# A change to a kernel

A Trainium2 kernel in raw Bass. Each change is traced through the code before it is run; then its result is given, and at the end why.

## The inputs

From the reference program:

~~~python
kernel_name = 'mk_adj_preln_d4_adj_256_5be0ea'
~~~

The reference program's inputs, by name, type and shape:

~~~text
x: float32 [4096, 256]
adj: int32 [4096, 4096]
L0_gnn_W: float32 [256, 256]
L0_gnn_a: float32 [4, 128]
L1_gnn_W: float32 [256, 256]
L1_gnn_a: float32 [512, 1]
L2_gnn_weights: float32 [4, 256, 64]
L2_gnn_biases: float32 [4, 64]
L2_gnn_phis: float32 [4, 128, 1]
L3_gnn_Wq: float32 [256, 256]
L3_gnn_bq: float32 [256]
L3_gnn_Wk: float32 [256, 256]
L3_gnn_bk: float32 [256]
L3_gnn_Wv: float32 [256, 256]
L3_gnn_bv: float32 [256]
~~~

## The kernel

This version passes the check below. Parts that the changes do not touch are left out, as marked.

~~~python
import concourse.bass as bass
from concourse import mybir
from contextlib import ExitStack
F32 = mybir.dt.float32
BF16 = mybir.dt.bfloat16
FP8 = mybir.dt.float8e4
I32 = mybir.dt.int32
I16 = mybir.dt.int16
ALU = mybir.AluOpType
ACT = mybir.ActivationFunctionType
AX = mybir.AxisListType.X
P = 128
N = 4096
D = 256
T = N // P
SLOTS = 24
KT = 10
EC = KT * P
FW = 1296
EPS = 1e-5
SEG = -1e38
# ... lines 22 to 27 stand in the diff
class Layer:
    def __init__(self, n, heads, slope, big):
        self.n, self.heads, self.slope, self.big = n, heads, slope, big
        self.hd = D // heads
        self.cols = 2 * D if n == 3 else D + heads
        self.row = D + heads + SLOTS // 2 if n == 0 else self.cols
LAYERS = [Layer(0, 4, 0.2, 1e30), Layer(1, 1, 0.01, 9e15), Layer(2, 4, 0.2, 1e9), Layer(3, 4, None, None)]
class Sem:
    def __init__(self, handle):
        self.h, self.n = handle, 0
class Queues:
    def __init__(self):
        self.q = {e: [] for e in ENGINES}
    def put(self, eng, fn, *waits, sem=None, by=1):
        self.q[eng].append((fn, waits, sem, by))
        if sem is not None:
            sem.n += by
            return sem, sem.n
    def emit(self, eng, e, i=None, per=None):
        seen = {}
        for fn, waits, sem, by in self.q[eng]:
# ... lines 49 to 60 left out
            if sem is not None:
                ins.then_inc(sem.h, by)
def wide(ap, axis, n):
    a = ap.unsqueeze(axis)
    shape = list(a.shape)
    shape[axis] = n
    return a.to_broadcast(shape)
def last_of(*instructions):
    return instructions[-1]
class Dense:
    def __init__(self, nc, ctx, io, sems):
        self.nc, self.io, self.sems = nc, io, sems
        self.phases = []
        sb = lambda n, s, d=F32: ctx.enter_context(nc.sbuf_tensor("d_" + n, s, d))
# ... lines 75 to 80 left out
        self.cols = sb("cols", [P, N])
        self.v = sb("v", [P, T, D])
        self.kt = sb("kt", [P, 2, N])
        self.ident = sb("ident", [P, P])
        self.one = sb("one", [1, P])
        self.rowid = sb("rowid", [P, 1])
        self.wx = sb("wx", [P, 2, 3 * D])
        self.bx = sb("bx", [1, 3 * D])
# ... lines 89 to 91 left out
        self.hT = sb("hT", [P, 2, P])
        self.pr = sb("pr", [P, 3 * D])
        self.qT = sb("qT", [P, 2, P])
        self.y = sb("y", [P, D])
        self.st = sb("st", [P, 16])
        self.s = sb("s", [P, 4])
        self.xd = [io["x"]] + [dr(f"x{n}", [N, D]) for n in range(1, 4)] + [io["out"]]
        self.vd, self.hd = dr("vd", [N, D]), dr("hd", [N, D])
# ... lines 100 to 102 left out
    def begin(self):
        self.Q, self.at, self.before = Queues(), None, {s: s.n for s in self.sems.values()}
    def step(self, eng, fn, dma=False):
        self.at = self.Q.put(eng, fn, self.at, sem=self.sems["dma" if dma else eng], by=16 if dma else 1)
    def end(self, n):
        per = {s: s.n - self.before[s] for s in self.before}
# ... lines 109 to 115 left out
        for Q, n, per, final in self.phases:
# ... lines 117 to 125 left out
    def load(self, out, src):
        self.step("scalar", lambda e, i=None: e.dma_start(out, src(i) if callable(src) else src,
                                                       allow_slow_non_contiguous=True), dma=True)
    def store(self, dst, src):
        self.step("scalar", lambda e, i=None: e.dma_start(dst(i) if callable(dst) else dst, src,
                                                       allow_slow_non_contiguous=True), dma=True)
    def rows(self, dram):
        return lambda i: dram[bass.ds(i * P, P), :]
    def weights(self, L):
        io, wx, ab, bx = self.io, self.wx, self.ab, self.bx
        H, hd = L.heads, L.hd
        load_weights(L, io, wx, ab, bx, self.load)
        if L.n == 3:
            return
        for s in (1, 0):
            dst = D + (H if s == 0 else 0)
            self.step("vector", lambda e, i=None, s=s: e.tensor_tensor(
                self.c16[:, 0:2 * D].rearrange("p (k n) -> p k n", k=2), wx[:, :, 0:D],
                wide(ab[:, s, :], 1, 2), ALU.mult))
            self.step("vector", lambda e, i=None, dst=dst: e.tensor_reduce(
                wx[:, :, dst:dst + H], self.c16[:, 0:2 * D].rearrange("p (k h d) -> p k h d", k=2, h=H), AX, ALU.add))
            if L.n == 2:
                self.step("vector", lambda e, i=None, s=s: e.tensor_tensor(
                    self.c16[0:1, 0:D], bx[0:1, 0:D], ab[0:1, s, :], ALU.mult))
                self.step("vector", lambda e, i=None, dst=dst: e.tensor_reduce(
                    bx[0:1, dst:dst + H], self.c16[0:1, 0:D].rearrange("p (h d) -> p h d", h=H), AX, ALU.add))
    def prologue(self, L, ps):
        st, x, h, pr = self.st, self.x, self.h, self.pr
        H = L.heads
# ... lines 155 to 166 left out
        cols = 3 * D if L.n == 3 else D + 2 * H
# ... lines 168 to 193 left out
    def attend(self, L, ps):
        H, hd = L.heads, L.hd
        c16, a16, mk, st, y, x = self.c16, self.a16, self.mk, self.st, self.y, self.x
# ... lines 197 to 202 left out
        V = lambda fn: self.step("vector", fn)
# ... lines 204 to 274 left out
        for L in LAYERS:
# ... lines 276 to 301 left out
class Sparse:
    def __init__(self, nc, ctx, io, ps):
        self.nc, self.io, self.ps = nc, io, ps
        self.Q = Queues()
        sem = lambda n: Sem(ctx.enter_context(nc.semaphore("s_" + n)))
        self.sv, self.ss, self.sp, self.sg = sem("v"), sem("s"), sem("p"), sem("g")
        self.s_adj = [sem(f"adj{n}") for n in range(3)]
        self.s_x = [sem(f"x{n}") for n in range(8)]
        self.s_w = sem("w")
        self.s_lst, self.s_sym = sem("lst"), sem("sym")
        self.s_flag = sem("flag")
        self.s_seg = sem("seg")
        self.s_d0 = [sem("d00"), sem("d01")]
        self.s_tab = [sem("tab0"), sem("tab1")]
        self.s_qst = [sem("qs0"), sem("qs1")]
        self.s_qld = [sem("ql0"), sem("ql1")]
        self.s_gat = [sem("gat0"), sem("gat1")]
        self.s_out = sem("out")
        dr = lambda n, s, d=F32: nc.dram_tensor("s_" + n, s, d).ap()
        self.flag_d, self.sym_d = dr("flag", [1, 1], I32), dr("sym", [1, 1], I32)
        self.seg_d = dr("segments", [T, FW], BF16)
        self.tab_d = [dr(f"tab{L.n}", [N, L.row]) for L in LAYERS]
        self.q_d = dr("q", [N, 3 * D], BF16)
# ... lines 325 to 331 stand in the diff
        self.lst = ji[:].rearrange("p (t s) -> p t s", t=T)
        self.irel, self.idx = (ji[:, T * KT * n:T * KT * (n + 1)].rearrange("p (t k) -> p t k", t=T) for n in range(2))
        self.idx = self.idx.bitcast(I32)
        self.wx, self.bx = sb("wx", [P, 2, 3 * D + 8]), sb("bx", [1, 3 * D + 8])
        self.tb = sb("tb", [P, 4 * 264])
        self.hb = sb("hb", [P, 2, D])
        self.hT = sb("hT", [P, 2, 2, P])
        self.stat = sb("stat", [P, 64])
        self.si = [sb(f"si{n}", [P, T, 4], BF16) for n in range(3)]
        self.sr = sb("sr", [P, 16])
        self.tmp = sb("tmp", [P, 2, 512])
        self.qs = sb("qs", [P, 2, 3 * D], BF16)
        with ExitStack() as own:
            s2 = lambda n, s, d=F32: sb(n, s, d, own)
            self.adj, self.ks = s2("adj", [P, 3, N], I32), s2("ks", [P, 2, N], I32)
            self.key, self.junk = s2("key", [P, N], I32), s2("junk", [P, N], mybir.dt.uint8)
            self.deg = s2("deg", [P, T])
            early = self.qs[:].rearrange("p b n -> p (b n)").bitcast(F32)
            self.cand = early[:, 0:256].rearrange("p (c n) -> p c n", c=2)
            self.cand2 = early[:, 256:384]
            self.lst16 = early[:, 0:T * SLOTS // 2]
            self.met = self.qs[:].rearrange("p b n -> p (b n)")[:, 0:40 * SLOTS]
# ... lines 354 to 369 stand in the diff
            self.sc, self.sc2 = s2("sc", [P, 160]), s2("sc2", [P, 192])
            self.y = s2("y", [P, D])
            self.em = s2("em", [P, D])
            self.rc = s2("rc", [P, 2, 4])
            self.own, self.hit = s2("own", [P, 2, 40]), s2("hit", [P, 40])
            self.missed = s2("missed", [P, 16])
            self.qr = s2("qr", [P, D])
    def V(self, fn, *w):
        return self.Q.put("vector", fn, *w, (self.sv, self.sv.n - 1), sem=self.sv)
    def S_(self, fn, *w):
        return self.Q.put("scalar", fn, *w, (self.ss, self.ss.n - 1), sem=self.ss)
    def PE(self, fn, *w):
# ... lines 382 to 389 stand in the diff
        ident, ones, iota1 = self.ident, self.ones, self.iota1
        a = self.G(lambda e: e.memset(ident[:], 0.0))
        self.t_ident = self.G(lambda e: e.affine_select(
            out=ident[:], in_=ident[:], compare_op=ALU.not_equal, fill=1.0, base=0, pattern=[[-1, P]],
            channel_multiplier=1), a)
        self.t_ones = self.G(lambda e: e.memset(ones[:], 1.0))
# ... lines 396 to 401 stand in the diff
                                     self.io["x"].rearrange("(t p) d -> p t d", p=P)[:, 4 * g:4 * g + 4, :]))
    def weights(self, L, *free):
        wx, bx, tmp = self.wx, self.bx, self.tmp
        ab = tmp[:, 0, :].rearrange("p (s n) -> p s n", s=2)
        prod = tmp[:, 1, :].rearrange("p (k n) -> p k n", k=2)
        H = L.heads
        w = []
        load_weights(L, self.io, wx, ab, bx, lambda out, src: w.append(self.dma(self.s_w, out, src, *free)))
        t = w[-1]
        if L.n != 3:
            for s in (1, 0):
                dst = D + (H if s == 0 else 0)
                a = self.V(lambda e, s=s: e.tensor_tensor(prod, wx[:, :, 0:D], wide(ab[:, s, :], 1, 2), ALU.mult), t)
                t = self.V(lambda e, dst=dst: e.tensor_reduce(
                    wx[:, :, dst:dst + H], prod.rearrange("p k (h d) -> p k h d", h=H), AX, ALU.add), a)
                if L.n == 2:
                    a = self.V(lambda e, s=s: e.tensor_tensor(prod[0:1, 0, :], bx[0:1, 0:D], ab[0:1, s, :], ALU.mult), t)
                    t = self.V(lambda e, dst=dst: e.tensor_reduce(
                        bx[0:1, dst:dst + H], prod[0:1, 0, :].rearrange("p (h d) -> p h d", h=H), AX, ALU.add), a)
        self.t_w = t
    def find(self, filler):
        adj, ks, key = self.adj, self.ks, self.key
# ... lines 424 to 453 left out
        for _ in chain:
            pass
        self.t_deg = dg
    def bound(self, loads):
        wx, bx, io = self.wx, self.bx, self.io
# ... lines 459 to 464 left out
        V, S_ = self.V, self.S_
# ... lines 466 to 488 left out
    def decide(self):
        lst, deg, sm, ps = self.lst, self.deg, self.small, self.ps
        a = self.V(lambda e: e.tensor_copy(self.lst16.bitcast(I16).rearrange("p (t s) -> p t s", t=T), lst), self.t_lst)
        self.t_lst16 = self.dma(self.s_lst, self.tab_d[0].rearrange("(t p) d -> p t d", p=P)[:, :, D + 4:D + 4 + SLOTS // 2],
                                self.lst16.rearrange("p (t s) -> p t s", t=T), a)
# ... lines 494 to 499 left out
        V = self.V
# ... lines 501 to 511 left out
        d = V(lambda e: e.tensor_tensor(sm[:, 3, :], sm[:, 3, :], sm[:, 2, :], ALU.add), d, b)
        d = V(lambda e: e.reduce_sum(self.stat[:, 63:64], sm[:, 3, :], AX), d)
        d = V(lambda e: e.tensor_tensor(self.stat[0:1, 63:64], self.stat[0:1, 63:64], self.stat[0:1, 61:62], ALU.add),
              d, self.t_bound)
        p = self.PE(lambda e: e.matmul(self.bank(0, 64, 1)[0:1, :], self.stat[:, 63:64], self.ones[:, 0:1], start=True,
                                       stop=True), d, self.t_off)
        self.flag = self.adj[0:1, 1, 0:1]
        f = V(lambda e: e.tensor_scalar(self.flag, self.bank(0, 64, 1)[0:1, :], float(3 * N + 1), None, ALU.is_equal), p)
        self.t_flag = self.dma(self.s_flag, self.flag_d, self.flag, f)
# ... lines 521 to 527 stand in the diff
            e.iota(self.i24[:], [[1, SLOTS]], base=0, channel_multiplier=0, allow_small_or_imprecise_dtypes=True),
            e.iota(rl[:, :, 25:26], [[0, T]], base=1, channel_multiplier=1, allow_small_or_imprecise_dtypes=True)))
        self.t_own = self.G(lambda e: e.iota(self.own[:, 0, :].rearrange("p (t k) -> p t k", t=4), [[P, 4], [0, KT]], base=0,
                                             channel_multiplier=0, allow_small_or_imprecise_dtypes=True), self.t_flag)
        t_end = V(lambda e: e.tensor_tensor(sm[:, 6, :], sm[:, 5, :], self.deg[:], ALU.add), self.t_off)
        t_beg = V(lambda e: e.tensor_scalar(sm[:, 7, :], sm[:, 5, :], -1.0, 0.5, ALU.mult, ALU.add), t_end)
        V(lambda e: e.tensor_copy(rl[:, :, 0:SLOTS], lst[:]), t_c)
        a = V(lambda e: e.tensor_copy(rl[:, :, 24:25], sm[:, 5, :].unsqueeze(2)))
        a = V(lambda e: e.tensor_copy(rh[0][:], rl[:]), a)
# ... lines 537 to 548 stand in the diff
                t = 4 * g + j
                def rows(e, t=t, j=j, h=h):
                    for k in range(KT):
                        for s in range(2):
                            m = e.matmul(self.bank(4 * h + j, 26 * k, 26), ST[:, t, P * k:P * k + P], rh[s][:, t, :],
                                         start=(s == 0), stop=(s == 1))
                    return m
                pe = self.PE(rows, st[t], t_rh, used[h])
            B = ps[:, 2048 * h:2048 * h + 2048].rearrange("p (j n) -> p j n", j=4)[:, :, 0:260].rearrange(
                "p j (k s) -> p j k s", k=KT)
            kk4 = self.kk[:].rearrange("p (j k) -> p j k", j=4)
            eq4 = self.eq[:].rearrange("p (j k) s -> p j k s", j=4)
            a = V(lambda e, B=B, kk4=kk4: e.tensor_tensor(kk4, wide(self.eix[:], 1, 4), B[:, :, :, 24], ALU.subtract), pe)
            b = V(lambda e, B=B, g=g: e.tensor_copy(self.irel[:, 4 * g:4 * g + 4, :], B[:, :, :, 25]))
            a = V(lambda e: e.tensor_tensor(self.eq[:], wide(self.i24[:], 1, 40), wide(self.kk[:], 2, SLOTS),
                                            ALU.is_equal), a)
            a = V(lambda e, B=B, eq4=eq4: e.tensor_tensor(eq4, eq4, B[:, :, :, 0:24], ALU.mult), a)
            used[h] = a
# ... lines 567 to 586 stand in the diff
        H = L.heads
        cols = D + 2 * H
        mv = st[:, 24:32].rearrange("p (j s) -> p j s", j=4)
        f = self.free
        for j in range(m):
            a = V(lambda e, j=j: e.bn_stats(st[:, 6 * j:6 * j + 6], xs[:, q0 + j, :]), *w, f.get("mv"))
            if j % 2:
                yield
        for j in range(m):
            a2 = V(lambda e, j=j: e.bn_aggr(mv[:, j, :], st[:, 6 * j:6 * j + 6]), a)
        yield
        a = V(lambda e: e.tensor_scalar(st[:, 32:32 + m], mv[:, 0:m, 1], EPS, None, ALU.add), a2)
        a = S_(lambda e: e.activation(st[:, 36:36 + m], st[:, 32:32 + m], ACT.Sqrt), a)
        yield
        a = V(lambda e: e.reciprocal(st[:, 40:40 + m], st[:, 36:36 + m]), a)
        yield
        a = V(lambda e: e.scalar_tensor_tensor(st[:, 44:44 + m], mv[:, 0:m, 0], -1.0, st[:, 40:40 + m], ALU.mult, ALU.mult), a,
              f.get("nmr"))
# ... lines 605 to 677 stand in the diff
        a = V(lambda e: e.tensor_copy(si[0][:, sl, 0:H], src), s1, *[f.get("si")])
        yield
        a = V(lambda e: e.tensor_tensor(r, src, si[0][:, sl, 0:H], ALU.subtract), a)
        yield
        a = V(lambda e: e.tensor_copy(si[1][:, sl, 0:H], r), a)
        yield
        a = V(lambda e: e.tensor_tensor(si[2][:, sl, 0:H], r, si[1][:, sl, 0:H], ALU.subtract), a)
        f["tb"] = d
        f["tbv"] = a
        self.t_si = a
        self.t_tab = [d]
        yield
    def gather(self, L, n, t0, G):
        b = n % 2
        W = L.row
        gb = self.gb[:, b, :]
        first = n < 2
        for c in range(G * KT):
            t, k = t0 + c // KT, c % KT
            last = self.free.get(("gb", b, c // KT)) if k == 0 else None
# ... lines 698 to 704 stand in the diff
                         wide(self.seg_d[t0:t0 + G, 512 * half:512 * half + HW], 1, H), self.t_seg,
                         self.free.get(f"d0{b}"))
        return tok, d
    def scores(self, L, n, t0, G, tok):
        V, S_, PE, ps = self.V, self.S_, self.PE, self.ps
        b, H = n % 2, L.heads
        GH = G * H
        f = self.free
        got, d0t = tok
        W = L.row
        g4 = self.gb[:, b, 0:G * KT * W].rearrange("p (t k w) -> p t k w", t=G, k=KT)
# ... lines 716 to 719 left out
        pv = g4[:, :, :, pcol].rearrange("p t k h -> p k t h")
        if L.n == 3:
            for t in range(G):
                for c in range(5):
                    bk = (0, 6)[c % 2]
                    def expand(e, t=t, c=c, bk=bk):
                        for i in range(2):
                            k = 2 * c + i
                            for s in range(3):
# ... lines 729 to 740 stand in the diff
                    yield
                self.query(t0 + t + 2, pe)
            for s in range(2):
                c = S_(lambda e, s=s: e.activation(twice[:, :, s, :], raw[:, 4 * s:4 * s + HC, :], ACT.Copy), a,
# ... lines 745 to 751 stand in the diff
                        o = k * GH + t * H
                        for s in range(3):
# ... lines 754 to 764 stand in the diff
                                                            raw[:, 4 * s:4 * s + HC, :], ALU.mult, ALU.max), a,
                      f.get("twice"))
            f["sc"] = a
        pc = ps[0:2 * GH, 1024:1024 + HE]
        def turn(e):
# ... lines 770 to 776 stand in the diff
        a = V(lambda e: e.tensor_tensor_scan(F, d0[:, 0:HE], pc, SEG, ALU.add, ALU.max), pe, d0t, f.get("F"))
        yield
        a = V(lambda e: e.tensor_tensor_scan(F[:, ::-1], d0[:, HE:0:-1], F[:, ::-1], SEG, ALU.add, ALU.max), a)
# ... lines 780 to 793 stand in the diff
        if L.n == 1:
            V(lambda e: e.memset(pv, 1.0))
            pd = self.pw[:, 0:KT * G].rearrange("p (k t h) -> p k t h", k=KT, t=G)
# ... lines 797 to 803 stand in the diff
        V = self.V
        m = KT * G
        g16 = self.gb[:, n % 2, 0:m * LAYERS[0].row].bitcast(I16).rearrange("p (c w) -> p c w", c=m)
        theirs = g16[:, :, 2 * (D + 4):2 * (D + 4) + SLOTS]
        met = self.met[:, 0:m * SLOTS].rearrange("p (c s) -> p c s", c=m)
        irel = self.irel[:, t0:t0 + G, :].rearrange("p t k -> p (t k)")
        own, hit = self.own[:, 1, 0:m], self.hit[:, 0:m]
        a = V(lambda e: e.scalar_tensor_tensor(own, irel, float(P * t0), self.own[:, 0, 0:m], ALU.add, ALU.add),
              self.t_own)
        a = V(lambda e: e.tensor_tensor(met, theirs, wide(own, 2, SLOTS), ALU.is_equal), a, got, self.t_lst16)
        yield
        self.t_met = V(lambda e: e.tensor_reduce(hit, met, AX, ALU.add), a)
        a = V(lambda e: e.scalar_tensor_tensor(hit, hit, -1.0, irel, ALU.add, ALU.mult), self.t_met)
        yield
# ... lines 818 to 829 stand in the diff
            self.t_ql[t] = self.dma(self.s_qld[t % 2], self.qs[:, t % 2, :], self.q_d[P * t:P * t + P, :], free,
                                    *self.t_tab3)
    def combine(self, L, n, t0, G):
        V, S_, PE, ps, xs = self.V, self.S_, self.PE, self.ps, self.xs
        b, H, hd = n % 2, L.heads, L.hd
        f = self.free
        W = L.row
        g4 = self.gb[:, b, 0:G * KT * W].rearrange("p (t k w) -> p t k w", t=G, k=KT)
        lo, v0 = (D - 4, D) if L.n == 3 else (0, 0)
        p0 = D - 4 if L.n == 3 else D
        width = 260 if L.n == 3 else D + H
        def out(t):
# ... lines 842 to 878 stand in the diff
            x = xs[:, tt, :]
            y3 = self.y[:].rearrange("p (h d) -> p h d", h=H)
            rc = self.rc[:, tt % 2, :]
# ... lines 882 to 892 stand in the diff
                    a = V(lambda e: e.scalar_tensor_tensor(x, self.y[:], 0.0, x, ALU.max, ALU.add), a)
                    yield
                    a = V(lambda e: e.scalar_tensor_tensor(x, self.em[:], -1.0, x, ALU.add, ALU.add), ex, a)
                else:
                    a = V(lambda e: e.tensor_tensor(x, x, self.y[:], ALU.add), a)
            if L.n == 3:
                self.t_out = self.dma(self.s_out, self.io["out"][P * tt:P * tt + P, :], x, a)
# ... lines 900 to 910 stand in the diff
        for s in sizes:
            groups.append((t0, s))
            t0 += s
        nxt = LAYERS[L.n + 1] if L.n < 3 else None
        self.t_si_all = self.t_si
        if L.n == 3:
            self.t_tab3 = list(self.t_tab)
            self.t_ql = {}
# ... lines 919 to 925 stand in the diff
            for _ in self.scores(L, n, t0, G, tok[n]):
                next(side, None)
                next(side, None)
            if L.n == 0:
                for _ in self.mutual(n, t0, G, tok[n][0]):
                    next(side, None)
            for _ in self.combine(L, n, t0, G):
                next(side, None)
            for _ in side:
                pass
            if n + 2 < len(groups):
                tok.append(self.gather(L, n + 2, *groups[n + 2]))
            if nxt:
                side = self.tables(nxt, t0, G, (self.t_x_new,))
        if L.n == 0:
            self.symmetric(len(groups))
# ... lines 942 to 948 stand in the diff
            for g in range(8):
                for n, _ in enumerate(self.tables(LAYERS[0], 4 * g, 4, (self.t_x[g],))):
                    if n % 6 == 5:
                        yield
        pace = tables()
        self.find(pace)
        for _ in pace:
            pass
        self.decide()
    def run(self):
        self.edges()
        for L in LAYERS[:2]:
            self.layer(L)
    def rest(self):
        for L in LAYERS[2:]:
            self.layer(L)
        self.Q.put("sync", lambda e: e.nop(), self.t_out)
def program(nc, x, adj, W0, a0, W1, a1, weights, biases, phis, Wq, bq, Wk, bk, Wv, bv, out):
    io = dict(x=x, adj=adj, W0=W0, a0=a0, W1=W1, a1=a1, weights=weights, biases=biases, phis=phis,
              Wq=Wq, bq=bq, Wk=Wk, bk=bk, Wv=Wv, bv=bv, out=out)
    with ExitStack() as ctx:
        ps = ctx.enter_context(nc.psum_tensor("ps", [P, 4096], F32))
        banks = [ps[:, 512 * n:512 * n + 512] for n in range(8)]
        sems = {n: Sem(ctx.enter_context(nc.semaphore("g_" + n))) for n in ENGINES + ("dma",)}
# ... lines 973 to 977 left out
        head, s.Q = s.Q, Queues()
# ... lines 979 to 982 left out
        middle, s.Q = s.Q, Queues()
# ... lines 984 to 986 left out
        def choose(name, e, flag, sem, at, sparse):
            e.wait_ge(sem.h, 16)
# ... lines 989 to 1001 left out
        def _(e):
            both_paths("sync", e)
        @block.gpsimd
        def _(e):
            both_paths("gpsimd", e)
        @block.scalar
        def _(e):
            both_paths("scalar", e)
        @block.vector
        def _(e):
            both_paths("vector", e)
        @block.tensor
        def _(e):
# ... lines 1015 to 1017 left out
def kernel(**inputs):
# ... lines 1019 to 1024 left out
    for name in _INS:
        a = _np.ascontiguousarray(inputs[name])
        arrays[f"in_{name}_dram"] = a
        args.append(nc.dram_tensor(f"in_{name}_dram", a.shape, _mybir.dt.from_np(a.dtype), kind="ExternalInput").ap())
    args.append(nc.dram_tensor("out_0_dram", (4096, 256), _mybir.dt.float32, kind="ExternalOutput").ap())
# ... lines 1030 to 1032 left out
~~~

## The check

Each version is built for the chip and then run in the instruction-level simulator with its race detector on. The run must end, and the outputs must be finite and agree with the reference within bounds. A version can fail by a data race, a semaphore race, a deadlock, NaN or inf, wrong values, a read of memory that it has not written, or a refusal by the build. The simulator fills memory that was never written with NaN and refuses most reads of bytes that still belong to an earlier tile. The race detector takes semaphore waits and drains, with what follows from them, as order. Queue order serves between TensorE's matmuls and transposes, except in the row-tile case below; on another engine it does not order a compute instruction's write after an earlier compute instruction's read, whatever the distance. It also counts as data races, when nothing orders them, two engines on one PSUM bank and 32-partition quadrant, reads included; two matmuls from different row tiles of one tiling mode into one bank and quadrant; and two Pool instructions in which different Q7 cores both read or both write the same 16 partitions, the cores being counted from each operand's start partition. A wait on an engine's compute instruction covers its earlier compute instructions. Most reads of SBUF or PSUM bytes last written under another tensor's name are refused, padding included.

## Change 1, to the kernel above

~~~diff
--- before.py
+++ after.py
@@ -22,6 +22,7 @@
 HC = 6
 HE = HC * P
 HW = HE + 8
+EARLY = 60
 GW = D + 8
 REACH = 4900.0
 ENGINES = ("sync", "gpsimd", "scalar", "vector", "tensor")
@@ -325,7 +326,7 @@
         def sb(n, s, d=F32, c=ctx):
             return c.enter_context(nc.sbuf_tensor("s_" + n, s, d))
         self.ident, self.iota1 = sb("ident", [P, P]), sb("iota1", [P, P])
-        self.ones = sb("ones", [P, P])
+        self.ones, self.ident8 = sb("ones", [P, P]), sb("ident8", [P, P], FP8)
         self.xs = sb("xs", [P, T, D])
         self.ST = sb("ST", [P, T, EC], FP8)
         ji = sb("ji", [P, T * SLOTS])
@@ -354,16 +355,20 @@
             self.small = early[:, 480:736].rearrange("p (s t) -> p s t", s=8)
         with ExitStack() as own:
             s2 = lambda n, s, d=F32: sb(n, s, d, own)
-            self.iotaE, self.sgn = s2("iotaE", [P, EC]), s2("sgn", [P, 2, EC], BF16)
-            self.rl = s2("rl", [P, T, 26])
+            s2("early", [P, EARLY * LAYERS[0].row])
             self.rh = [s2("rh0", [P, T, 26], BF16), s2("rh1", [P, T, 26], BF16)]
-            self.eq, self.kk, self.jv = s2("eq", [P, 40, 24]), s2("kk", [P, 40]), s2("jv", [P, 40])
+            self.kk, self.jv = s2("kk", [P, 40]), s2("jv", [P, 40])
             self.eix, self.i24 = s2("eix", [P, KT]), s2("i24", [P, SLOTS])
-            self.irt, self.seg, self.segb = s2("irt", [T, EC]), s2("seg", [T, FW]), s2("segb", [T, FW], BF16)
+            u = s2("u", [P, 2 * EC + T * 26 + 40 * 24 + 16])
+            self.iotaE = u[:, 0:EC]
+            self.sgn = u[:, EC:2 * EC].bitcast(BF16).rearrange("p (b n) -> p b n", b=2)
+            self.rl = u[:, 2 * EC:2 * EC + T * 26].rearrange("p (t s) -> p t s", t=T)
+            self.eq = u[:, 2 * EC + T * 26:2 * EC + T * 26 + 960].rearrange("p (c s) -> p c s", c=40)
+            self.irt, self.seg, self.segb = u[0:T, 0:EC], u[0:T, EC:EC + FW], u[0:T, EC + FW:EC + FW + FW // 2].bitcast(BF16)
         with ExitStack() as own:
             s2 = lambda n, s, d=F32: sb(n, s, d, own)
             self.gb = s2("gb", [P, 2, 40 * 272])
-            self.S = s2("S", [P, 2, 5, P])
+            self.S = s2("S", [P, 2, 4, P])
             self.F = s2("F", [32, HE])
             self.d0 = s2("d0", [32, 2, HW], BF16)
             self.pw = s2("pw", [P, 40])
@@ -382,8 +387,8 @@
         return self.Q.put("tensor", fn, *w, sem=self.sp)
     def G(self, fn, *w):
         return self.Q.put("gpsimd", fn, *w, sem=self.sg)
-    def dma(self, sem, out, src, *w):
-        return self.Q.put("sync", lambda e: e.dma_start(out, src, allow_slow_non_contiguous=True), *w, sem=sem, by=16)
+    def dma(self, sem, out, src, *w, eng="sync"):
+        return self.Q.put(eng, lambda e: e.dma_start(out, src, allow_slow_non_contiguous=True), *w, sem=sem, by=16)
     def bank(self, b, a=0, n=512):
         return self.ps[:, 512 * b + a:512 * b + a + n]
     def constants(self):
@@ -396,6 +401,7 @@
         self.t_iota1 = self.G(lambda e: e.iota(iota1[:], [[1, P]], base=1, channel_multiplier=0,
                                                allow_small_or_imprecise_dtypes=True))
         self.t_key = self.G(lambda e: e.iota(self.key[:], [[1, N]], base=1, channel_multiplier=0))
+        self.G(lambda e: e.tensor_scalar(self.ident8[:], ident[:], 1.0, None, ALU.mult, saturate=False), self.t_ident)
         self.t_x = []
         for g in range(8):
             self.t_x.append(self.dma(self.s_x[g], self.xs[:, 4 * g:4 * g + 4, :],
@@ -521,7 +527,7 @@
     def edges(self, filler=None):
         sm, lst, rl, rh, ST = self.small, self.lst, self.rl, self.rh, self.ST
         V, ps = self.V, self.ps
-        t_e = self.G(lambda e: e.iota(self.iotaE[:], [[1, EC]], base=0, channel_multiplier=0,
+        t_e = self.G(lambda e: e.iota(self.iotaE, [[1, EC]], base=0, channel_multiplier=0,
                                       allow_small_or_imprecise_dtypes=True), self.t_flag)
         t_c = self.G(lambda e: last_of(
             e.iota(self.eix[:], [[P, KT]], base=0, channel_multiplier=1, allow_small_or_imprecise_dtypes=True),
@@ -537,12 +543,13 @@
         t_rh = V(lambda e: e.tensor_tensor(rh[1][:], rl[:], rh[0][:], ALU.subtract), a)
         st, tok = [], []
         for t in range(T):
-            g = self.S_(lambda e, t=t: e.activation(self.sgn[:, t % 2, :], self.iotaE[:], ACT.Sign,
+            g = self.S_(lambda e, t=t: e.activation(self.sgn[:, t % 2, :], self.iotaE, ACT.Sign,
                                                     bias=sm[:, 7, t:t + 1]), t_e, t_beg, st[t - 2] if t > 1 else None)
-            st.append(V(lambda e, t=t: e.scalar_tensor_tensor(ST[:, t, :], self.iotaE[:], sm[:, 6, t:t + 1],
+            st.append(V(lambda e, t=t: e.scalar_tensor_tensor(ST[:, t, :], self.iotaE, sm[:, 6, t:t + 1],
                                                               self.sgn[:, t % 2, :], ALU.is_lt, ALU.is_equal,
                                                               saturate=False), g))
         used = [None, None]
+        self.t_idx = []
         for g in range(8):
             h = g % 2
             for j in range(4):
@@ -567,20 +574,21 @@
             a = V(lambda e: e.tensor_reduce(self.jv[:], self.eq[:], AX, ALU.add), a)
             t_idx = V(lambda e, g=g: e.tensor_scalar(self.idx[:, 4 * g:4 * g + 4, :].rearrange("p t k -> p (t k)"),
                                                      self.jv[:], -1.0, 0.0, ALU.add, ALU.max), a)
-        self.t_idx = t_idx
+            self.t_idx.append(t_idx)
         def back(e):
             for k in range(KT):
                 m = e.transpose(ps[0:T, P * k:P * k + P], self.irel[:, :, k], self.ident[:])
             return m
         p = self.PE(back, b, self.t_ident, *used)
-        z = V(lambda e: e.memset(self.seg[:], SEG), t_idx)
-        a = c = V(lambda e: e.tensor_copy(self.irt[:], ps[0:T, 0:EC]), p)
+        z = V(lambda e: e.memset(self.seg, SEG), t_idx)
+        a = c = V(lambda e: e.tensor_copy(self.irt, ps[0:T, 0:EC]), p)
         a = V(lambda e: e.tensor_tensor(self.seg[:, 1:EC], self.irt[:, 1:EC], self.irt[:, 0:EC - 1], ALU.not_equal), a, z)
         a = V(lambda e: e.tensor_scalar(self.seg[:, 1:EC], self.seg[:, 1:EC], SEG, None, ALU.mult), a)
-        a = V(lambda e: e.tensor_copy(self.segb[:], self.seg[:]), a)
-        self.t_seg = self.dma(self.s_seg, self.seg_d, self.segb[:], a)
-        for b in ("sx", "pc", "pt", "o4", "o5"):
-            self.free[b] = c
+        a = V(lambda e: e.tensor_copy(self.segb, self.seg[:]), a)
+        self.t_seg = self.dma(self.s_seg, self.seg_d, self.segb, a)
+        for b in range(8):
+            self.free["bank", b] = c
+        self.t_scratch = c = self.t_seg
     def tables(self, L, q0, m, w=()):
         V, S_, PE, ps, st = self.V, self.S_, self.PE, self.ps, self.stat
         xs, tb, hb, hT, wx = self.xs, self.tb, self.hb, self.hT, self.wx
@@ -605,73 +613,85 @@
         yield
         tbq = tb[:].rearrange("p (j n) -> p j n", j=4)
         qs = self.qs
-        for j in range(m):
+        def turned(j):
             t = q0 + j
             b = t % 2
             h = tbq[:, j, 0:D] if L.n == 1 else hb[:, b, :]
-            hd = S_(lambda e, h=h, t=t, j=j: e.activation(h, xs[:, t, :], ACT.Relu, bias=st[:, 44 + j:45 + j],
-                                                        scale=st[:, 40 + j:41 + j]), a,
-                    f.get("tb") if L.n == 1 else f.get(f"hb{b}"))
+            hd = S_(lambda e: e.activation(h, xs[:, t, :], ACT.Relu, bias=st[:, 44 + j:45 + j], scale=st[:, 40 + j:41 + j]),
+                    a, f.get("tb") if L.n == 1 else f.get(f"hb{b}"))
             f["nmr"] = hd
-            tr = PE(lambda e, h=h: last_of(*[e.transpose(self.bank(6, P * k, P), h[:, P * k:P * k + P], self.ident[:])
-                                             for k in range(2)]), hd, f.get("hTps"), self.t_ident)
+            tr = PE(lambda e: last_of(*[e.transpose(self.bank(6, P * k, P), h[:, P * k:P * k + P], self.ident[:])
+                                        for k in range(2)]), hd, f.get(("bank", 6)), self.t_ident)
             f[f"hb{b}"] = tr
             yield
-            cp = S_(lambda e, b=b: e.activation(hT[:, b, :, :].rearrange("p k m -> p (k m)"), self.bank(6, 0, D),
-                                                ACT.Copy), tr, f.get(f"hT{b}"))
-            f["hTps"] = cp
-            yield
+            cp = S_(lambda e: e.activation(hT[:, b, :, :].rearrange("p k m -> p (k m)"), self.bank(6, 0, D), ACT.Copy),
+                    tr, f.get(f"hT{b}"))
+            f["bank", 6] = cp
+            yield hd, cp
+        def projected(j, hd, cp):
+            t = q0 + j
+            b = t % 2
+            def proj(out, a, c, bias):
+                def run(e):
+                    for k in range(2):
+                        x = e.matmul(out, hT[:, b, k, :], wx[:, k, a:c], start=(k == 0), stop=(k == 1 and not bias))
+                    if bias:
+                        x = e.matmul(out, self.ones[0:1, :], self.bx[0:1, a:c], start=False, stop=True)
+                    return x
+                return run
             if L.n == 3:
-                def kv(e, b=b):
-                    for c in range(2):
-                        e.matmul(self.bank(6, D, D), hT[:, b, c, :], wx[:, c, 0:D], start=(c == 0), stop=False)
-                    e.matmul(self.bank(6, D, D), self.ones[0:1, :], self.bx[0:1, 0:D], start=False, stop=True)
-                    for c in range(2):
-                        e.matmul(self.bank(7), hT[:, b, c, :], wx[:, c, D:3 * D], start=(c == 0), stop=False)
-                    return e.matmul(self.bank(7), self.ones[0:1, :], self.bx[0:1, D:3 * D], start=False, stop=True)
-                pr = PE(kv, cp, self.t_w, f.get("pr"), self.t_ones)
-                f[f"hT{b}"] = pr
+                kv, qp = self.bank(7), self.bank(0, 0, D)
+                pk = PE(proj(kv, D, 3 * D, True), cp, self.t_w, f.get(("bank", 7)), self.t_ones)
+                pq = PE(proj(qp, 0, D, True), f.get(("bank", 0)))
+                f[f"hT{b}"] = f["wx"] = pq
                 yield
                 kvt = tb[:, 512 * b:512 * b + 512]
-                s1 = S_(lambda e, kvt=kvt: e.activation(kvt, self.bank(7), ACT.Copy), pr, f.get(f"kv{b}"))
-                f[f"kv{b}"] = self.dma(self.s_tab[b], self.tab_d[3][P * t:P * t + P, :], kvt, s1)
-                q, qp = qs[:, b, :], self.bank(6, D, D)
-                s2 = S_(lambda e, q=q, qp=qp: e.activation(q[:, 0:D], qp, ACT.Copy, scale=0.125), pr, f.get(f"qs{b}"))
+                s1 = S_(lambda e: e.activation(kvt, kv, ACT.Copy), pk, f.get(f"kv{b}"))
+                f["bank", 7] = s1
+                f[f"kv{b}"] = self.dma(self.s_tab[b], self.tab_d[3][P * t:P * t + P, :], kvt, s1, eng="scalar")
+                q = qs[:, b, :]
+                s2 = S_(lambda e: e.activation(q[:, 0:D], qp, ACT.Copy, scale=0.125), pq, f.get(f"qs{b}"))
                 yield
-                r = V(lambda e, q=q, qp=qp: e.scalar_tensor_tensor(self.qr[:], qp, 0.125, q[:, 0:D], ALU.mult, ALU.subtract),
+                r = V(lambda e: e.scalar_tensor_tensor(self.qr[:], qp, 0.125, q[:, 0:D], ALU.mult, ALU.subtract),
                       s2, f.get("qr"))
-                f["pr"] = f["hTps"] = r
+                f["bank", 0] = r
                 yield
-                s3 = S_(lambda e, q=q: e.activation(q[:, D:2 * D], self.qr[:], ACT.Copy), r)
+                s3 = S_(lambda e: e.activation(q[:, D:2 * D], self.qr[:], ACT.Copy), r)
                 yield
-                r = V(lambda e, q=q: e.tensor_tensor(q[:, 2 * D:3 * D], self.qr[:], q[:, D:2 * D], ALU.subtract), s3)
+                r = V(lambda e: e.tensor_tensor(q[:, 2 * D:3 * D], self.qr[:], q[:, D:2 * D], ALU.subtract), s3)
                 f["qr"] = r
                 f[f"qs{b}"] = self.dma(self.s_qst[b], self.q_d[P * t:P * t + P, :], q, r)
                 yield
-                continue
-            def proj(e, b=b):
-                for c in range(2):
-                    m = e.matmul(self.bank(7, 0, cols), hT[:, b, c, :], wx[:, c, 0:cols], start=(c == 0),
-                                 stop=(c == 1 and L.n < 2))
-                if L.n == 2:
-                    m = e.matmul(self.bank(7, 0, cols), self.ones[0:1, :], self.bx[0:1, 0:cols], start=False, stop=True)
-                return m
-            pr = PE(proj, cp, self.t_w, f.get("pr"), self.t_ones)
-            f[f"hT{b}"] = pr
+                return
+            pr = PE(proj(self.bank(7, 0, cols), 0, cols, L.n == 2), cp, self.t_w, f.get(("bank", 7)), self.t_ones)
+            f[f"hT{b}"] = f["wx"] = pr
             yield
             if L.n == 1:
-                v = V(lambda e, t=t: e.tensor_tensor(xs[:, t, :], xs[:, t, :], self.bank(7, 0, D), ALU.add), pr, hd)
-                s1 = S_(lambda e, j=j: e.activation(tbq[:, j, D:D + 2], self.bank(7, D, 2), ACT.Copy), v, f.get("tb"))
-                f["pr"] = s1
+                v = V(lambda e: e.tensor_tensor(xs[:, t, :], xs[:, t, :], self.bank(7, 0, D), ALU.add), pr, hd)
+                s1 = S_(lambda e: e.activation(tbq[:, j, D:D + 2], self.bank(7, D, 2), ACT.Copy), v, f.get("tb"))
             else:
-                s1 = S_(lambda e, j=j: e.activation(tbq[:, j, 0:cols], self.bank(7, 0, cols), ACT.Copy), pr, f.get("tb"))
-                f["pr"] = s1
+                s1 = S_(lambda e: e.activation(tbq[:, j, 0:cols], self.bank(7, 0, cols), ACT.Copy), pr, f.get("tb"))
+            f["bank", 7] = self.t_s1 = s1
             yield
+        def steps(g):
+            for x in g:
+                if x is None:
+                    yield
+                else:
+                    done.append(x)
+                    yield
+        done = []
+        yield from steps(turned(0))
+        for j in range(m):
+            if j + 1 < m:
+                yield from steps(turned(j + 1))
+            yield from projected(j, *done[j])
+        s1 = self.t_s1
         if L.n == 3:
             self.t_tab = [f["kv0"], f["kv1"], f["qs0"], f["qs1"]]
             return
         d = self.dma(self.s_tab[0], self.tab_d[L.n].rearrange("(t p) d -> p t d", p=P)[:, q0:q0 + m, 0:D + H],
-                     tbq[:, 0:m, 0:D + H], s1)
+                     tbq[:, 0:m, 0:D + H], s1, eng="scalar")
         sl = slice(q0, q0 + m)
         src = tbq[:, 0:m, D + H:D + 2 * H]
         si, r = self.si, self.sr[:, 0:m * H].rearrange("p (j h) -> p j h", j=m)
@@ -698,7 +718,8 @@
             tok = self.Q.put("gpsimd", lambda e, c=c, t=t, k=k: e.indirect_dma_start(
                 gb[:, W * c:W * c + W], None, self.tab_d[L.n],
                 bass.IndirectOffsetOnAxis(ap=self.idx[:, t, k:k + 1], axis=0)),
-                *(self.t_tab if first else ()), self.t_idx, self.t_seg, last, sem=self.s_gat[b], by=16)
+                *(self.t_tab if first else ()), self.t_idx[t // 4],
+                self.t_seg if L.n == 0 and b * 40 + c >= EARLY else None, last, sem=self.s_gat[b], by=16)
         H = L.heads
         for half in range(2):
             d = self.dma(self.s_d0[b], self.d0[half * G * H:(half + 1) * G * H, b, :],
@@ -729,12 +750,12 @@
                                 m = e.matmul(self.bank(bk, D * i, D), self.ST[:, t0 + t, P * k:P * k + P],
                                              self.qs[:, (t0 + t) % 2, D * s:D * s + D], start=(s == 0), stop=(s == 2))
                         return m
-                    pe = PE(expand, self.t_ql[t0 + t], f.get(f"qx{bk}"))
+                    pe = PE(expand, self.t_ql[t0 + t], f.get(("bank", bk)))
                     pr = self.tmp[:, (t0 + t + c) % 2, :].rearrange("p (k d) -> p k d", k=2)
                     v = V(lambda e, t=t, c=c, bk=bk, pr=pr: e.tensor_tensor(
                         pr, self.bank(bk).rearrange("p (k d) -> p k d", k=2), g4[:, t, 2 * c:2 * c + 2, 0:D], ALU.mult),
                         pe, got)
-                    f[f"qx{bk}"] = v
+                    f["bank", bk] = v
                     a = V(lambda e, t=t, c=c, pr=pr: e.tensor_reduce(
                         sc[:, 2 * c:2 * c + 2, t, :], pr.rearrange("p k (h d) -> p k h d", h=4), AX, ALU.add), v,
                         f.get("sc"))
@@ -745,7 +766,7 @@
                        f.get("twice"))
             f["sc"] = a = c
         else:
-            sx = self.bank(0, 0, KT * GH)
+            sx = self.bank(3, 0, KT * GH)
             def expand(e):
                 for t in range(G):
                     for k in range(KT):
@@ -754,11 +775,11 @@
                             m = e.matmul(sx[:, o:o + H], self.ST[:, t0 + t, P * k:P * k + P],
                                          self.si[s][:, t0 + t, 0:H], start=(s == 0), stop=(s == 2))
                 return m
-            pe = PE(expand, self.t_si_all, f.get("sx"))
+            pe = PE(expand, self.t_si_all, f.get(("bank", 2)))
             f["si"] = pe
             a = V(lambda e: e.tensor_tensor(sc, sx.rearrange("p (k t h) -> p k t h", k=KT, t=G), pv, ALU.add), pe, got,
                   f.get("sc"))
-            f["sx"] = a
+            f["bank", 2] = a
             yield
             for s in range(2):
                 a = V(lambda e, s=s: e.scalar_tensor_tensor(twice[:, :, s, :], raw[:, 4 * s:4 * s + HC, :], L.slope,
@@ -770,7 +791,7 @@
             for k in range(HC):
                 x = e.transpose(pc[:, P * k:P * k + P], twice[:, k, :, :].rearrange("p s n -> p (s n)"), self.ident[:])
             return x
-        pe = PE(turn, a, f.get("pc"))
+        pe = PE(turn, a, f.get(("bank", 2)))
         f["twice"] = pe
         yield
         F, d0 = self.F[0:2 * GH, :], self.d0[0:2 * GH, b, :]
@@ -780,14 +801,13 @@
         f[f"d0{b}"] = a
         yield
         a = V(lambda e: e.tensor_tensor(F, pc, F, ALU.subtract), a)
-        f["pc"] = a
-        yield
-        pt = self.bank(7 if L.n == 3 else 1, 0, HC * 2 * GH)
+        yield
+        pt = self.bank(2, 0, HC * 2 * GH)
         def turn_back(e):
             for k in range(HC):
                 x = e.transpose(pt[:, 2 * k * GH:2 * (k + 1) * GH], F[:, P * k:P * k + P], self.ident[0:2 * GH, 0:2 * GH])
             return x
-        pe = PE(turn_back, a, f.get("pt"))
+        pe = PE(turn_back, a)
         f["F"] = pe
         yield
         pd = pv
@@ -797,7 +817,7 @@
         pt5 = pt.rearrange("p (k s t h) -> p k s t h", k=HC, s=2, t=G)
         for s in range(2):
             for t in range(G):
-                self.t_p = f["pt"] = S_(lambda e, s=s, t=t: e.activation(
+                self.t_p = f["bank", 2] = S_(lambda e, s=s, t=t: e.activation(
                     pd[:, 5 * s:5 * s + 5, t, :], pt5[:, s:s + 5, s, t, :], ACT.Exp), pe, f.get("pw"))
         yield
     def mutual(self, n, t0, G, got):
@@ -818,12 +838,12 @@
         self.t_missed = V(lambda e: e.reduce_sum(self.missed[:, n:n + 1], hit, AX), a)
         yield
     def symmetric(self, groups):
-        missed, o = self.missed, self.bank(0, 0, 1)[0:1, :]
+        missed, o = self.missed, self.bank(2, 0, 1)[0:1, :]
         a = self.V(lambda e: e.reduce_sum(missed[:, 15:16], missed[:, 0:groups], AX), self.t_missed)
         p = self.PE(lambda e: e.matmul(o, missed[:, 15:16], self.ones[:, 0:1], start=True, stop=True), a,
-                    self.free["sx"])
+                    self.free["bank", 2])
         sym = missed[0:1, 14:15].bitcast(I32)
-        self.free["sx"] = v = self.V(lambda e: e.tensor_scalar(sym, o, 0.0, None, ALU.is_equal), p)
+        self.free["bank", 2] = v = self.V(lambda e: e.tensor_scalar(sym, o, 0.0, None, ALU.is_equal), p)
         self.t_sym = self.dma(self.s_sym, self.sym_d, sym, v)
     def query(self, t, free=None):
         if t < T:
@@ -842,37 +862,48 @@
             ob = 4 + (t0 + t) % 2
             o = self.bank(ob, 0, width)
             return (ob, o, o[:, 4:260], o[:, 0:4]) if L.n == 3 else (ob, o, o[:, 0:D], o[:, D:D + H])
+        ks = 4 if L.n == 3 else 0
+        banks = {0: (0, 1), 1: (0, 1), 2: (1,), 3: (1, 7)}[L.n]
         def weigh(t):
-            tt = t0 + t
-            ob, o, _, _ = out(t)
-            m = None
             if L.n != 1:
                 vv = g4[:, t, :, v0:v0 + D].rearrange("p k (h d) -> p k h d", h=H)
-                m = V(lambda e: e.tensor_tensor(vv, vv, wide(g4[:, t, :, p0:p0 + H], 3, hd), ALU.mult), self.t_p)
-            for half in range(2):
-                for i in range(5):
-                    k = 5 * half + i
-                    irel = self.irel[:, tt, k:k + 1]
-                    if L.n == 1:
-                        s = V(lambda e, half=half, i=i, irel=irel, k=k: e.tensor_scalar(
-                            self.S[:, half, i, :], self.iota1[:], irel, self.pw[:, k * G + t:k * G + t + 1], ALU.is_equal, ALU.mult),
-                            f.get(f"S{half}"), self.t_p)
-                    else:
-                        s = V(lambda e, half=half, i=i, irel=irel: e.tensor_scalar(
-                            self.S[:, half, i, :], self.iota1[:], irel, None, ALU.is_equal),
-                            f.get(f"S{half}"), self.t_iota1)
-                def agg(e, half=half):
-                    for i in range(5):
-                        k = 5 * half + i
-                        x = e.matmul(o, self.S[:, half, i, :], g4[:, t, k, lo:lo + width], start=(k == 0),
-                                     stop=(k == KT - 1))
-                    return x
-                pe = PE(agg, m, s, f.get(f"o{ob}"))
-                f[f"S{half}"] = pe
-                yield
-            f["gb", b, t] = pe
-            f["pw"] = s
-            self.t_agg[t] = pe
+                m = [S_(lambda e, k=k, h=h: e.activation(vv[:, k, h, :], vv[:, k, h, :], ACT.Copy,
+                                                         scale=g4[:, t, k, p0 + h:p0 + h + 1]), self.t_p)
+                     for k in range(ks) for h in range(H)][-1:] if ks else []
+                m.append(V(lambda e: e.tensor_tensor(vv[:, ks:], vv[:, ks:], wide(g4[:, t, ks:, p0:p0 + H], 3, hd),
+                                                     ALU.mult), self.t_p))
+                return m
+            return []
+        def stage(t, u, z, bk):
+            n = min(4, KT - 4 * u)
+            def turn(e):
+                for i in range(n):
+                    k = 4 * u + i
+                    x = e.matmul(self.bank(bk, P * i, P), self.ST[:, t0 + t, P * k:P * k + P], self.ident8[:],
+                                 start=True, stop=True)
+                return x
+            pe = PE(turn, f.get(("bank", bk)))
+            if L.n == 1:
+                for i in range(n):
+                    o = (4 * u + i) * G + t
+                    s = S_(lambda e, i=i, o=o: e.activation(self.S[:, z, i, :], self.bank(bk, P * i, P), ACT.Copy,
+                                                            scale=self.pw[:, o:o + 1]), pe, self.t_p, f.get(f"S{z}"))
+                f["pw"] = s
+            else:
+                s = S_(lambda e: e.activation(self.S[:, z, 0:n, :].rearrange("p i n -> p (i n)"), self.bank(bk, 0, P * n),
+                                              ACT.Copy), pe, f.get(f"S{z}"))
+            f["bank", bk] = s
+            return s
+        def add(t, u, z, s, m):
+            ob, o, _, _ = out(t)
+            def agg(e):
+                for i in range(min(4, KT - 4 * u)):
+                    k = 4 * u + i
+                    x = e.matmul(o, self.S[:, z, i, :], g4[:, t, k, lo:lo + width], start=(k == 0), stop=(k == KT - 1))
+                return x
+            f[f"S{z}"] = pe = PE(agg, *m, s, f.get(("bank", ob)) if u == 0 else None)
+            if u == 2:
+                f["gb", b, t] = self.t_agg[t] = pe
         def finish(t):
             tt = t0 + t
             ob, o, ov, op = out(t)
@@ -882,11 +913,11 @@
             r = V(lambda e: e.reciprocal(rc[:, 0:H], op), self.t_agg[t])
             if L.n == 1:
                 a = V(lambda e: e.scalar_tensor_tensor(x, ov, rc[:, 0:1], x, ALU.mult, ALU.add), r)
-                f[f"o{ob}"] = a
+                f["bank", ob] = a
             else:
                 a = V(lambda e: e.tensor_tensor(y3, ov.rearrange("p (h d) -> p h d", h=H),
                                                 wide(rc[:, 0:H], 2, hd), ALU.mult), r)
-                f[f"o{ob}"] = a
+                f["bank", ob] = a
                 if L.n == 0:
                     c = V(lambda e: e.tensor_scalar(self.em[:], self.y[:], 0.0, None, ALU.min), a)
                     ex = S_(lambda e: e.activation(self.em[:], self.em[:], ACT.Exp), c)
@@ -900,11 +931,21 @@
             self.t_x_new = a
             yield
         self.t_agg = {}
-        yield from weigh(0)
+        before = None
         for t in range(G):
-            if t + 1 < G:
-                yield from weigh(t + 1)
-            yield from finish(t)
+            m = weigh(t)
+            for u in range(3):
+                z, bk = self.staged % 2, banks[self.staged % len(banks)]
+                self.staged += 1
+                now = (t, u, z, stage(t, u, z, bk), m)
+                if before:
+                    add(*before)
+                before = now
+                yield
+            if t:
+                yield from finish(t - 1)
+        add(*before)
+        yield from finish(G - 1)
     def layer(self, L):
         sizes = [2] * 16 if L.n == 3 else [4] * 7 + [2, 2]
         groups, t0 = [], 0
@@ -919,7 +960,7 @@
             self.query(0)
             self.query(1)
         if nxt:
-            self.weights(nxt, self.free["pr"])
+            self.weights(nxt, self.free["wx"])
         tok = [self.gather(L, n, *groups[n]) for n in range(2)]
         side = iter(())
         for n, (t0, G) in enumerate(groups):
@@ -942,7 +983,7 @@
         for _ in side:
             pass
     def look(self):
-        self.free = {}
+        self.free, self.t_s1, self.staged = {}, None, 0
         self.constants()
         self.weights(LAYERS[0])
         def tables():
~~~

### Trace

1. Hunks in order.
 - `EARLY = 60`. `ident8` is a new FP8 tile.
 - The second scratch phase gets a pad `early`, and `iotaE`, `sgn`, `rl`, `eq`, `irt`, `seg`, `segb` become views of one `u`. `S` shrinks to 2×4×P.
 - `dma` gains `eng`. A Pool `tensor_scalar` fills `ident8`.
 - `t_idx` becomes a list, `free["bank", b]` is set for all 8 banks, and `tables` is pipelined as `turned`/`projected` with L3's query in bank 0.
 - `gather` waits on `t_idx[t // 4]`, and on `t_seg` only for layer 0 slots ≥ 60.
 - `sx` moves to bank 3 and `pt` to bank 2. `symmetric` uses bank 2.
 - `combine` makes S by PE transposition of ST (`stage`) and ScalarE evacuation, where V formerly built it from `iota1` and `irel`. `add` does the aggregation.
 - `weights` waits on `free["wx"]`, and `look` seeds `t_s1` and `staged`.

2. Scratch layout, bytes per partition from the common base. `gb` is 2·40·272·4 = 87040. `early` is 60·272·4 = 65280, then rh 3328, kk and jv 320, eix 40, i24 96, and u 4368·4 = 17472, ending near 86536. Could an early gather hit `u` or `rh`? Slot 59 ends at 65280 exactly, and slots from 60 (n=1, c ≥ 20) wait on `t_seg`, whose DMA follows the V chain. S starts at 87040, past `u`. Below 65280 lay `adj` and part of `ks`. The flag's DMA is waited on by Pool through `t_flag`, and `t_idx[0]` is a V token after the flag chain. The readers inside `find` are left out.

3. Overlaps within `u`. `irt` covers words 0..1279 (iotaE), `seg` 1280..2575 (sgn and 16 words of rl), `segb` 2576..3223 (inside rl, which ends at 3392). `z` waits on `t_idx`, the last V instruction. ScalarE's reads of iotaE precede `g`, which each `st[t]` awaits. The copy `c` is issued after `z` and waits on (sv, n-1), which is `t_idx`. All names are `u`, so no foreign-name read arises. This closes.

4. PSUM banks in scores. `pc` spans columns 1024..1791, banks 2 and 3. `sx` in bank 3 is keyed by `("bank", 2)`: V's add frees it, `turn` waits on it, `turn_back` waits on V's `pc` subtract, and Exp becomes the new token. The next group's `sx` waits for Exp. `symmetric` waits likewise. Banks 2 and 3 are consistent.

5. Other banks. Layer 2's `stage` uses only bank 1, while L3's tables use 6, 7 and 0. In bank 0, `s2` (ScalarE) reads and `r` (V) waits on `s2` before reading. Layer 3's `stage` uses 1 and 7, its `expand` 0 and 6, each under its own key. In layer 1's tables, `s1` waits on `v`. No two-engine collision appears.

6. `ident8`: written by Pool after `t_ident`; PE never names its token. The later Pool token `t_e` is awaited by the ScalarE `g`, then `st`, then PE rows, so the write is covered. Both operands of `stage` are FP8, and the product gives S[edge,row] as before. Each `stage` has at most 4·128 = 512 columns, one bank.

7. `free["wx"]`: set by every `projected`, last by PE, the only reader of `wx` there. For layer 2's weights, `tmp` was last read by V under the old `t_w`, on which that PE waited. This holds.

8. Layer 3 `weigh`: k 0..3 on ScalarE, 4..9 on V, each after `t_p`. Both tokens are in `m`, and `add` waits on `*m`. The slices are [P,6,4,64] on each side. Layers 0 and 2 have `ks = 0` and the V token. Layer 1 returns `[]`, so which V writes into `gb` did the removed waits cover there?

9. Layer 1, in scores: `if L.n == 1: V(lambda e: e.memset(pv, 1.0))`. It is queued after `turn_back` and its token is dropped. `pv` is the H = 1 column of each row in `gb`, and `width` is D + H = 257, so `g4[:, t, k, lo:lo + width]` in `agg` streams that column as the sum of weights. PE must therefore follow the memset.
 Formerly `s` was a V `tensor_scalar` queued later, and `PE(agg, m, s, ...)` waited on it, which covered the memset.

10. Layer 1, group n=0, t=0, u=0 now.
 - Exp waits on `pe` (turn_back), not the memset.
 - `stage`'s PE waits on `("bank", 0)` or `("bank", 1)`, ScalarE's token from layer 0.
 - The S copy waits on `pe`, `self.t_p` and `f["S0"]`/`f["S1"]`: ScalarE and PE tokens.
 - `add` waits on `*[]`, `s` and `("bank", 4)`. The last is a V token from layer 0's final groups, before this memset.
 No V token at or after the memset is reached.

11. Could another path supply it? `side = iter(())` in group 0, so no tables interleave V waits into ScalarE. `S_` adds only ScalarE's own semaphore. `turn_back` waited on V's subtract, before the memset. `finish(0)` is queued at t=1, after some adds, and its V work waits for PE, not the reverse. For t=1, bank 5's token is old too; only t=2, waiting on `finish(0)`'s V, covers the memset.

12. In time, the memset writes 40 strided elements while Exp, `stage` and copies run, so the values might often be right. The detector counts only waits and drains, and the V write against the PE read of the same SBUF bytes has neither. Otherwise PE could read column 256 of the gathered row in place of 1.0.

13. Layer 0 seems ordered: V's multiply token is in `m`. No build refusal or wait cycle was found: every token names an instruction already queued. The missing edge in layer 1 is structural and present on every schedule, so it ranks first. The forecast is a data race on `gb` between VectorE's `memset(pv, 1.0)` and TensorE's `agg`.

Verdict before the run: it fails with a data race (chance of passing: 5 in 100).

### Result

The version failed with a data race.

~~~text
RaceCondition: Single-core race (core 0)
READ(s_tab0) without proper synchronization with prior op WRITE(s_tab0) that updates s_lst to 16, but this READ only waited on s_lst >= 0. Both are SDMA packets (numbered per (queue, engine) ring, over the whole run, in the order their producers registered them): prior is packets on HWDGE queue of SP (qSPDynamicHW) engines 0,1,2,3,4,5,6,7,8,9,10,11,12,13,14,15 (#47 on engine 0); current is packet #0 on SWDGE queue 0 (qPoolDynamic) engine 0: different DMA queues, and nothing but a waited semaphore orders packets across queues. Remedy: wait the earlier DMA's semaphore before issuing the later on [cut]
Prior Instruction I-187 :  SP DMACopy wait:S[s_v]>=835 out=[dt.float32@s_tab0_set+260:[[272, 128], [34816, 32], [1, 12]]] in=[dt.float32@s_qs_set:[[768, 128], [12, 32], [1, 12]]] queue=qSPDynamicHW mode=Copy oob_is_err=True cce_op=AluOpType.bypass single_packet=False ant_dge_precooked=True  update:S[s_lst]+=16
Current Instruction I-669 :  PL DMACopy out=[dt.float32@s_gb_set:[[21760, 128], [1, 272]]] in=[dt.float32@s_tab0_set:[[272, 4096], [1, 272]], dt.int32@s_ji_set+320:[[768, 128], [1, 1]], R[Pool_last_index_667]] queue=qPoolDynamic mode=Copy oob_is_err=True cce_op=AluOpType.bypass single_packet=False ant_dge_precooked=False  update:S[s_gat0]+=16
~~~

## Trying a fix

I-187 is `decide`'s copy of `lst16` into `tab_d[0]`: 12 words of each row from offset D + 4 = 260, raising `s_lst` to 16. I-669 is the gather for t = 0, k = 0 (idx starts at word 320 of `ji`) and reads whole 272-word rows. `t_tab` names only table DMAs queued before `decide`, and `t_idx[0]` is a VectorE token. The old wait on `t_seg`, a later SP DMA likely on all 16 engines, covered the list write through its ordered completion; the change drops it below slot 60. The repair must supply `t_lst16`; waiting in `gather` keeps the early start, which restoring `t_seg` would lose. The same slip, a removed wait that covered a neighbour, stands in layer 1: `agg` lost VectorE's memset of `pv`, as steps 9 to 11 find. Its token is now returned by `weigh`.

~~~diff
--- before.py
+++ after.py
@@ -719,5 +719,5 @@
                 gb[:, W * c:W * c + W], None, self.tab_d[L.n],
                 bass.IndirectOffsetOnAxis(ap=self.idx[:, t, k:k + 1], axis=0)),
-                *(self.t_tab if first else ()), self.t_idx[t // 4],
+                *(self.t_tab if first else ()), self.t_idx[t // 4], self.t_lst16 if L.n == 0 else None,
                 self.t_seg if L.n == 0 and b * 40 + c >= EARLY else None, last, sem=self.s_gat[b], by=16)
         H = L.heads
@@ -813,5 +813,5 @@
         pd = pv
         if L.n == 1:
-            V(lambda e: e.memset(pv, 1.0))
+            self.t_pv = V(lambda e: e.memset(pv, 1.0))
             pd = self.pw[:, 0:KT * G].rearrange("p (k t h) -> p k t h", k=KT, t=G)
         pt5 = pt.rearrange("p (k s t h) -> p k s t h", k=HC, s=2, t=G)
@@ -874,5 +874,5 @@
                                                      ALU.mult), self.t_p))
                 return m
-            return []
+            return [self.t_pv]
         def stage(t, u, z, bk):
             n = min(4, KT - 4 * u)
~~~

Every layer 0 gather now follows the full count of 16 on `s_lst`, and layer 1's `agg` follows the memset. Both tokens are queued before their waiters, and neither producer depends on its waiter, so no cycle arises; no memory is added. The main risk is another dependency hidden by this early stop, perhaps in left-out readers of the first scratch phase or in the new bank and table order. That leaves passing likelier than not. Chance of passing: 70 in 100.

The patched version passed the check.

The run confirms that the patched version meets the check; it was not run on a chip. It does not test the hunks apart, so the memset race is read from the code, not proven by a message. The patch cures the list race: the first gather needs that wait, and later ones on Pool gain no real delay from it. It gives up only the gathers' start before the list store ends; `EARLY` and the narrowed `t_seg` wait stay. No further place to mend shows in the printed lines.

## Why change 1 failed

The deciding rule is in the message and on the Trainium skill's DMA page: only a waited semaphore orders DMAs across queues. Before the change `t_seg`, with its 32 rows, likely protected the lists; `t_flag`, a one-element store, runs on one engine and cannot replace it. `mutual` waits for `t_lst16` only on VectorE, which does not hold back the gather's read.

A chip is exposed too: stale lists would corrupt `met` and the symmetry flag, though the store may usually land in time (not run).

The trace in hindsight. The outcome was reached by a wrong cause. Steps 8 to 13 decided for `memset(pv, 1.0)` against `agg` in layer 1, while the reported pair is in layer 0, between two DMAs. Step 1 recorded the narrowed `t_seg` wait, but step 2 tested it only for SBUF overlap, and no step asked which DRAM writes it had covered.

Step 13 is false where it says "Layer 0 seems ordered". Its ranking rests on that sentence: the missing edge in layer 0 is just as much in the code, and layer 0 runs earlier.

The memset fault stands in the printed code, but the failing run does not show it. Step 2 left the readers inside `find` open; the patched version passed with the early gathers kept, and the check reported no race there.

To carry over. When a wait is dropped or narrowed, list what else it covered: for an engine's compute token the earlier compute instructions of that engine, for a DMA the earlier DMAs whose writes its completion follows, in DRAM as well as SBUF, and for either what its issuer had already waited for. For a gather of whole rows, find the writer of each column and check that the gather's waits, directly or through what follows from them, cover that writer's completion.
